# A change to a kernel

A Trainium2 kernel in raw Bass. Each change is traced through the code before it is run; then its result is given, and at the end why.

## The inputs

The reference program's inputs, by name, type and shape:

~~~text
x: float32 [16, 512, 128]
adj: int32 [16, 512, 512]
L0_gnn_weight: float32 [3, 128, 128]
L0_gnn_w_ih: float32 [384, 128]
L0_gnn_w_hh: float32 [384, 128]
L0_gnn_b_ih: float32 [384]
L0_gnn_b_hh: float32 [384]
L0_ffn_gamma: float32 [128]
L0_ffn_beta: float32 [128]
L0_ffn_Wr: float32 [128, 8]
L0_ffn_br: float32 [8]
L0_ffn_W1: float32 [8, 128, 256]
L0_ffn_b1: float32 [8, 256]
L0_ffn_W2: float32 [8, 256, 128]
L0_ffn_b2: float32 [8, 128]
L1_gnn_W: float32 [128, 128]
L1_gnn_a: float32 [256]
L1_ffn_W_fx: float32 [128, 512]
L1_ffn_b_fx: float32 [512]
L1_ffn_W_x: float32 [128, 512]
L1_ffn_b_x: float32 [512]
L1_ffn_W_slice: float32 [64, 64]
L1_ffn_b_slice: float32 [64]
L1_ffn_W_q: float32 [64, 64]
L1_ffn_W_k: float32 [64, 64]
L1_ffn_W_v: float32 [64, 64]
L1_ffn_W_out: float32 [512, 128]
L1_ffn_b_out: float32 [128]
L1_ffn_temperature: float32 [1, 8, 1, 1]
L2_gnn_W_msg: float32 [128, 128]
L2_gnn_W_upd: float32 [128, 128]
L2_gnn_bias: float32 [128]
L2_ffn_W_in: float32 [128, 644]
L2_ffn_conv_w: float32 [384, 4]
L2_ffn_conv_b: float32 [384]
L2_ffn_dt_bias: float32 [4]
L2_ffn_A_log: float32 [4]
L2_ffn_D: float32 [4]
L2_ffn_norm_w: float32 [256]
L2_ffn_W_out: float32 [256, 128]
L2_ffn_W_lin: float32 [128, 128]
L2_ffn_b_lin: float32 [128]
L3_gnn_Wq0: float32 [128, 128]
L3_gnn_bq0: float32 [128]
L3_gnn_Wk0: float32 [128, 128]
L3_gnn_bk0: float32 [128]
L3_gnn_Wv0: float32 [128, 128]
L3_gnn_bv0: float32 [128]
L3_gnn_Wq1: float32 [256, 128]
L3_gnn_bq1: float32 [128]
L3_gnn_Wk1: float32 [256, 128]
L3_gnn_bk1: float32 [128]
L3_gnn_Wv1: float32 [256, 128]
L3_gnn_bv1: float32 [128]
L3_gnn_Wout: float32 [384, 128]
L3_gnn_bout: float32 [128]
L3_ffn_attention_mask: float32 [8, 1, 1, 2048]
L3_ffn_wr: float32 [128, 1]
L3_ffn_br: float32 [1]
L3_ffn_w1: float32 [128, 512]
L3_ffn_b1: float32 [512]
L3_ffn_w2: float32 [512, 128]
L3_ffn_b2: float32 [128]
~~~

## The kernel

This version passes the check below. Parts that the changes do not touch are left out, as marked.

~~~python
from contextlib import ExitStack
import concourse.bass as bass
import numpy as np
from concourse import mybir
F32 = mybir.dt.float32
BF16 = mybir.dt.bfloat16
I32 = mybir.dt.int32
ALU = mybir.AluOpType
ACT = mybir.ActivationFunctionType
AX = mybir.AxisListType.X
P = 128
LANES = 2
D = 128
N = 512
T = N // P
# ... lines 16 to 21 stand in the diff
MI = MH * MD
TAPS = 4
AH, AD = 4, 32
# ... lines 25 to 27 left out
SCRATCH = 9216
# ... lines 29 to 55 left out
    at, out = 0, {}
# ... lines 57 to 62 left out
        self.eng, self.sem, self.n = eng, sem, 0
# ... lines 64 to 66 left out
    def wait(self):
        self.eng.wait_ge(self.sem, self.n)
def nth(k, b):
    return LANES * k + b + 1
def build(nc, x, adj, weights, raw, out, stop=99):
    graphs = x.shape[0]
    x_rows = x.rearrange("g (t p) d -> g p t d", p=P)
    adj_rows = adj.rearrange("g (t p) n -> g p t n", p=P)
# ... lines 75 to 80 left out
    with ctx:
        def sb(name, shape, dt=F32):
            return ctx.enter_context(nc.sbuf_tensor(name, shape, dt))
        def sem(name):
            return ctx.enter_context(nc.semaphore(name))
        weights_sb = sb("weights_sb", [P, w_cols])
# ... lines 87 to 92 stand in the diff
        ADJ = [sb(f"adj{b}", [P, T, N], I32) for b in range(LANES)]
        AF = [sb(f"adjf{b}", [P, T, N]) for b in range(LANES)]
        NM = [sb(f"nomask{b}", [P, T, N], BF16) for b in range(LANES)]
# ... lines 96 to 99 left out
        SC = [sb(f"scratch{b}", [P, SCRATCH]) for b in range(LANES)]
        PS = [[ctx.enter_context(nc.psum_tensor(f"ps{b}_{i}", [P, 512], F32)) for i in range(4)] for b in range(LANES)]
        def W(name, rows=P):
            a, n = w_at[name]
            return weights_sb[0:rows, a:a + n]
        def R(name, rows=P):
            a, n = raw_at[name]
            return SC[0][0:rows, a:a + n]
        def M(name, rows=P):
            a, n = made_at[name]
            return made_sb[0:rows, a:a + n]
        def cut(b, at, n, rows=P):
            return SC[b][0:rows, at:at + n]
        def ps(b, i, n=512, rows=P, at=0):
            return PS[b][i][0:rows, at:at + n]
        def tile(t, n=P):
            return slice(t * n, (t + 1) * n)
        def spread(ap, axis, shape):
            return ap.unsqueeze(axis).to_broadcast(shape)
        ident = W("ident")
# ... lines 120 to 126 left out
        F1_E, F1_EMX, F1_ES, F1_ER, F1_ET, F1_U = 7820, 8076, 8080, 8084, 8088, 8600
# ... lines 128 to 147 stand in the diff
                pe.matmul(ps(0, 0, 2), R("g1_wT"), R("g1_a"), start=True, stop=True)
# ... lines 149 to 159 left out
            def _(v):
# ... lines 161 to 185 left out
                v.wait_ge(prep_dve, 3)
                v.tensor_tensor(bs, bs, rtemp, ALU.mult)
                v.wait_ge(prep_act, 1)
                v.tensor_scalar(M("f2_nega"), M("f2_nega"), -1.0, None, ALU.mult)
            @block.scalar
            def _(act):
# ... lines 192 to 198 stand in the diff
            "h_ready", "h_back",
            "logit_psum", "half_gap", "gate_tanh", "gate_ready", "gT_psum", "gT_ready", "b2_psum", "b2_added", "hid_psum", "hid_ready", "y_psum", "combined",
# ... lines 201 to 204 left out
            "tv_ready", "sc_psum", "sc_shifted", "sc_exp", "sc_sum", "eT_psum", "eT_ready", "u_psum", "us_ready", "so_psum", "bout_added",
# ... lines 206 to 212 stand in the diff
        ]
        s = {name: sem(name) for name in names}
        first_sem, last_sem = s[names[0]].num, s[names[-1]].num
        assert last_sem - first_sem == len(names) - 1
        def turned(eng, b, layer, n):
# ... lines 218 to 237 stand in the diff
                        g = bass.ds(i * LANES + b, 1)
# ... lines 239 to 244 stand in the diff
                        return pe.matmul(o, lhsT, rhs, start=start, stop=stop, **k)
# ... lines 246 to 250 left out
                    def g0_messages(b, k):
                        if k == 0:
                            pe.wait_ge(s["xT_ready"], nth(G0, b))
# ... lines 254 to 257 left out
                            last = mm(ps(b, 1, D, P, t * D), h[:, tile(t)], W("g0_w")[:, tile(k)])
# ... lines 259 to 271 stand in the diff
                        for gate in range(2):
                            last = mm(ps(b, 2 + gate), W("g0_wih")[:, tile(gate)], ag, start=False)
                        last.then_inc(s["rz_psum"], 1)
                        mm(ps(b, 1), W("g0_wih")[:, tile(2)], ag).then_inc(s["n_psum"], 1)
                    def g0_back(b):
                        pe.wait_ge(s["h_ready"], nth(GNN0_STEPS - 1, b))
                        for t in range(T):
                            last = pe.transpose(ps(b, 0, P, P, t * P), XT[b][:, tile(t)], ident)
                        last.then_inc(s["h_back"], 1)
                    def f0_logits(b):
                        to_columns(b, F0)
                        pe.wait_ge(s["xT_ready"], nth(F0, b))
# ... lines 284 to 296 stand in the diff
                    def f0_hidden(b, e):
                        if e:
                            pe.wait_ge(s["hid_ready"], nth(e - 1, b))
                        for k in range(2):
                            last = mm(ps(b, k), W("f0_w1")[:, tile(2 * e + k)], XT[b][:, :])
# ... lines 302 to 310 stand in the diff
# ... lines 311 to 392 left out
                    def f1_mix(b):
# ... lines 394 to 399 left out
                        for h in range(SH):
                            half = SG * (h % 2)
# ... lines 402 to 420 left out
                    def g2_messages(b):
                        pe.wait_ge(s["h2_ready"], b + 1)
                        pe.wait_ge(s["adjf_ready"], b + 1)
# ... lines 424 to 428 left out
# ... lines 429 to 435 stand in the diff
# ... lines 436 to 441 left out
                    def f2_cumulate(b):
                        pe.wait_ge(s["da_ready"], b + 1)
# ... lines 444 to 451 stand in the diff
                        pe.wait_ge(s[f"cc_ready{b}"], 32)
                        pe.wait_ge(s["ac_ready"], b + 1)
# ... lines 454 to 488 stand in the diff
                                          start=k == 0, stop=k == 1)
                        pe.wait_ge(s["sq_ready"], b + 1)
# ... lines 491 to 493 left out
                        last.then_inc(s["ym_psum"], 1)
# ... lines 495 to 567 left out
                    def turns(f, *args):
                        for b in lanes:
# ... lines 570 to 584 stand in the diff
# ... lines 585 to 605 left out
                    if stop >= 6:
                        turns(f2_project)
# ... lines 608 to 616 stand in the diff
# ... lines 617 to 634 left out
                def _(act):
                    own = Steps(act, s["a_step"])
                    def f(o, a, func, **k):
                        return act.activation(o, a, func, **k)
                    def columns_out(b, k):
                        act.wait_ge(s["xT_psum"], nth(k, b))
                        if k == F0:
                            f(XT[b][:, :], ps(b, 0), ACT.Identity, scale=W("f0_gamma"), bias=W("f0_beta")).then_inc(s["xT_ready"], 1)
                        else:
                            f(XT[b][:, :], ps(b, 0), ACT.Copy).then_inc(s["xT_ready"], 1)
                    def g0_messages(b, k):
                        act.wait_ge(s["m_psum"], nth(k, b))
                        f(cut(b, G0_M, N), ps(b, 1), ACT.Copy).then_inc(s["m_ready"], 1)
                    def g0_gates(b, k):
                        act.wait_ge(s["rz_psum"], nth(k, b))
                        f(cut(b, G0_R, N), ps(b, 2), ACT.Sigmoid, bias=M("g0_brz")[:, 0:1]).then_inc(s["r_ready"], 1)
                        f(cut(b, G0_Z, N), ps(b, 3), ACT.Sigmoid, bias=M("g0_brz")[:, 1:2]).then_inc(s["z_ready"], 1)
                        act.wait_ge(s["u_ready"], nth(k, b))
                        f(cut(b, G0_U, N), cut(b, G0_U, N), ACT.Tanh, bias=W("g0_bih")[:, 2:3]).then_inc(s["n_ready"], 1)
# ... lines 654 to 660 left out
                    def f0_tanh(b):
                        act.wait_ge(s["half_gap"], b + 1)
                        th = cut(b, F0_TH, T * EXPERTS)
                        f(th, th, ACT.Tanh).then_inc(s["gate_tanh"], 1)
# ... lines 665 to 698 left out
                    def f1_attend(b):
# ... lines 700 to 703 left out
                        f(cut(b, F1_TV + N, N, SG), ps(b, 3, N, SG), ACT.Copy).then_inc(s["tv_ready"], 1)
                        act.wait_ge(s["sc_shifted"], b + 1)
                        e = cut(b, F1_E, PAIRS * SG)
                        f(e, e, ACT.Exp).then_inc(s["sc_exp"], 1)
                    def g2_project(b):
# ... lines 709 to 717 stand in the diff
                        for k in range(2):
# ... lines 719 to 741 stand in the diff
                    def g3_project(b, layer):
# ... lines 743 to 745 left out
                        for h in range(AH):
                            rows = slice(h * AD, (h + 1) * AD)
# ... lines 748 to 765 left out
                    def f3_hidden(b, k):
                        act.wait_ge(s["hid3_psum"], nth(k, b))
                        f(cut(b, F3_HID + k * N, N), ps(b, k % 2), ACT.Gelu_apprx_tanh, bias=W("f3_b1")[:, k:k + 1]).then_inc(s["hid3_ready"], 1)
                    def turns(g, *args):
                        for b in lanes:
# ... lines 771 to 782 stand in the diff
                        turns(columns_out, G1)
# ... lines 784 to 804 left out
                    if stop >= 6:
                        turns(columns_out, F2)
                        turns(f2_project)
# ... lines 808 to 815 stand in the diff
# ... lines 816 to 829 left out
                def _(v):
                    own = Steps(v, s["v_step"])
                    def tt(o, a, c, op):
                        return v.tensor_tensor(o, a, c, op)
                    def ts(o, a, s1, op0, s2=None, op1=ALU.bypass, **k):
                        return v.tensor_scalar(o, a, s1, s2, op0, op1, **k)
                    def stt(o, a, s1, c, op0, op1, **k):
                        return v.scalar_tensor_tensor(out=o, in0=a, scalar=s1, in1=c, op0=op0, op1=op1, **k)
                    def tiles(ap, n=T):
                        return ap.rearrange("p (t d) -> p t d", t=n)
                    def layernorm(b, n, src, column):
# ... lines 841 to 856 left out
                    def new_x(b, k, ins):
# ... lines 858 to 867 stand in the diff
                        v.wait_ge(s["aggr_psum"], nth(k, b))
                        v.tensor_copy(cut(b, G0_AG, N), ps(b, 1)).then_inc(s["aggr_ready"], 1)
                    def g0_gates(b, k):
# ... lines 871 to 879 left out
                        own(tt(r, r, z, ALU.mult))
                        own.wait()
# ... lines 882 to 888 stand in the diff
                        layernorm(b, 2, XN[b], F0)
                    def f0_gate(b):
# ... lines 891 to 898 left out
                        g4, e4 = (a.rearrange("p (t e f) -> p t e f", t=T, e=EXPERTS) for a in (gt, eq))
# ... lines 900 to 915 left out
                        stt(tiles(th), spread(sm, 2, [P, T, EXPERTS]), -0.5, tiles(lg), ALU.mult, ALU.add).then_inc(s["half_gap"], 1)
                    def f0_gate_end(b):
                        te = T * EXPERTS
                        sel, th, gate = cut(b, F0_SEL, te), cut(b, F0_TH, te), cut(b, F0_GATE, te)
                        v.wait_ge(s["gate_tanh"], b + 1)
# ... lines 921 to 935 stand in the diff
                        for t in range(T):
                            x = X[b][:, t, :]
                            last = stt(x, ps(b, 3 - e % 2, D, P, t * D), cut(b, F0_GATE + t * EXPERTS + e, 1), x, ALU.mult, ALU.add)
                        if e < EXPERTS - 1:
                            last.then_inc(s["combined"], 1)
# ... lines 941 to 1049 left out
                    def small(b, k):
                        return cut(b, F2_S + 16 * k, 16)
# ... lines 1052 to 1073 stand in the diff
                        vv, e, u, ln, d, z, q, dt, da = (small(b, k) for k in range(9))
                        v.wait_ge(s["dt_e"], b + 1)
                        ts(u, e, 1.0, ALU.add).then_inc(s["dt_u"], 1)
# ... lines 1077 to 1094 left out
                    def f2_turn(b):
                        dt = small(b, 7)
                        v.wait_ge(s["xs_T"], b + 1)
                        xd = cut(b, F2_XD, T * MI).rearrange("p (c h d) -> p c h d", c=T, h=MH)
# ... lines 1099 to 1102 left out
                        bb = cut(b, F2_BB, N).rearrange("p (c q n) -> p c q n", c=T, q=2)
                        b_rows = tiles(ps(b, 3))[:, :, 0:MS]
# ... lines 1105 to 1149 stand in the diff
                        own.wait()
                        tt(cut(b, F2_YG, 2 * N), cut(b, F2_YG, 2 * N), cut(b, F2_Z, 2 * N), ALU.mult).then_inc(s["yg_ready"], 1)
                    def f2_end(b):
                        v.wait_ge(s["ym_psum"], b + 1)
                        ts(small(b, 10)[:, 0:T], ps(b, 1, T), 1.0 / MI, ALU.mult, EPS, ALU.add).then_inc(s["ms_ready"], 1)
# ... lines 1155 to 1207 left out
                    def f3_end(b):
# ... lines 1209 to 1217 left out
                        last.then_inc(s["x_new"], 1)
                    def turns(g, *args):
                        for b in lanes:
                            g(b, *args)
# ... lines 1222 to 1239 stand in the diff
                                layernorm(b, 3, X[b], G1)
# ... lines 1241 to 1267 left out
                    if stop >= 6:
                        turns(f2_conv)
# ... lines 1270 to 1279 stand in the diff
                            if stop >= 7:
                                layernorm(b, 7, X[b], G3)
# ... lines 1282 to 1301 left out
                def _(g):
# ... lines 1303 to 1306 left out
                    def add_to_x(b, row, done):
                        g.tensor_tensor(X[b][:, :, :], X[b][:, :, :], spread(row, 1, [P, T, D]), ALU.add).then_inc(done, 1)
                    def f1_normalise(b, t):
                        sw = cut(b, F1_SW + t * N, N).rearrange("p (h g) -> p h g", g=SG)
                        g.wait_ge(s["sl_rsum"], nth(t, b))
                        g.tensor_tensor(sw, sw, spread(cut(b, F1_RI + t * SH, SH), 2, [P, SH, SG]), ALU.mult).then_inc(s["sw_ready"], 1)
# ... lines 1313 to 1318 stand in the diff
# ... lines 1319 to 1344 left out
                    if stop >= 6:
                        for b in lanes:
                            root(b, 6)
# ... lines 1348 to 1353 stand in the diff
# ... lines 1354 to 1371 left out
def lay_out(inputs):
    def rows(a, n=P):
# ... lines 1374 to 1419 left out
        at, width = columns_of(table)
# ... lines 1421 to 1439 left out
~~~

## The check

Each version is built for the chip and then run in the instruction-level simulator with its race detector on. The run must end, and the outputs must be finite and agree with the reference within bounds. A version can fail by a data race, a semaphore race, a deadlock, NaN or inf, wrong values, a read of memory that it has not written, or a refusal by the build. The simulator fills memory that was never written with NaN and refuses most reads of bytes that still belong to an earlier tile.

## Change 1, to the kernel above

~~~diff
--- before.py
+++ after.py
@@ -16,6 +16,7 @@
 EPS = 1e-5
 GNN0_STEPS = 3
 EXPERTS, EXPERT_H = 8, 256
+GATE_TURN = 4
 SH, SG, SD = 8, 64, 64
 PAIRS = SH // 2
 MH, MD, MS = 4, 64, 64
@@ -87,6 +88,7 @@
         made_sb = sb("made_sb", [P, made_cols])
         ident_big = sb("ident_big", [P, P], BF16)
         minus_half = sb("minus_half", [P, T])
+        XIN = [sb(f"x_in{b}", [P, T, D]) for b in range(LANES)]
         X = [sb(f"x{b}", [P, T, D]) for b in range(LANES)]
         XN = [sb(f"xn{b}", [P, T, 132]) for b in range(LANES)]
         XT = [sb(f"xT{b}", [P, N]) for b in range(LANES)]
@@ -128,20 +130,25 @@
         G2_UP, G2_DEG, G2_RD, G2_POS, G2_C, G2_O = 0, 512, 516, 520, 524, 528
         PAD = TAPS - 1
         CW = N + PAD + 1
-        F2_CIN, F2_XS, F2_CC, F2_Z, F2_XD, F2_BB, F2_GM, F2_MT, F2_CE, F2_XDD, F2_PV, F2_S = (
-            0, 1548, 3084, 3596, 4620, 5644, 6156, 6668, 7180, 7436, 7692, 7948)
-        F2_DD, F2_RE, F2_E, F2_YG, F2_SQ = 0, 512, 1024, 0, 4620
+        F2_CIN, F2_XS, F2_CC, F2_Z, F2_XD, F2_BB, F2_GM, F2_CE, F2_XDD, F2_S = (
+            0, 2048, 3840, 4352, 5376, 6400, 6912, 7424, 8192, 8960)
+        F2_E, F2_PV, F2_YG, F2_SQ = 0, 3072, 0, 5376
         G3_QZ, G3_K, G3_V, G3_P, G3_PT, G3_H, G3_MX, G3_SUM, G3_RI = 0, 2048, 2560, 3072, 5120, 7168, 8192, 8224, 8256
         G3_RING = 4
         G3_O = 3072
         F3_HID, F3_W, F3_CMP, F3_CNT, F3_SC, F3_Y = 0, 2048, 2056, 4616, 4640, 4650
         lanes = range(LANES)
-        loaded, prep_pe, prep_dve, prep_act = sem("weights_loaded"), sem("prep_pe"), sem("prep_dve"), sem("prep_act")
+        loaded, first_loaded = sem("weights_loaded"), sem("first_loaded")
+        prep_pe, prep_dve, prep_act = sem("prep_pe"), sem("prep_dve"), sem("prep_act")
         with nc.Block() as block:
             @block.sync
             def _(sp):
                 sp.dma_start(SC[0][:, 0:raw_cols], raw).then_inc(loaded, 16)
                 sp.dma_start(weights_sb[:, :], weights).then_inc(loaded, 16)
+                for b in lanes:
+                    sp.dma_start(XIN[b][:, :, :], x_rows[b]).then_inc(first_loaded, 16)
+                    sp.dma_start(ADJ[b][:, :, :], adj_rows[b]).then_inc(first_loaded, 16)
+                sp.wait_ge(first_loaded, 32 * LANES)
             @block.tensor
             def _(pe):
                 pe.wait_ge(loaded, 32)
@@ -192,7 +199,7 @@
                 act.wait_ge(loaded, 32)
                 act.activation(M("f2_nega"), R("f2_alog"), ACT.Exp).then_inc(prep_act, 1)
         names = [
-            "x_loaded0", "x_loaded1", "adj_loaded0", "adj_loaded1",
+            "next_loaded",
             "v_step", "g_step", "a_step",
             "x_new", "var_ready0", "var_ready1", "rstd_ready0", "rstd_ready1", "xn_ready", "xT_psum", "xT_ready", "masks_ready", "stored",
             "m_psum", "m_ready", "aggr_psum", "aggr_ready", "rz_psum", "n_psum", "r_ready", "z_ready", "u_ready", "n_ready",
@@ -206,7 +213,7 @@
             "adjf_ready", "h2_psum", "h2_ready", "upd_psum", "msg_psum",
             "xbc_psum", "dt_psum", "dt_v", "dt_e", "dt_u", "dt_ln", "xbc_ready", "zg_psum", "zg_ready", "conv_ready", "silu_ready", "cc_ready0", "cc_ready1",
             "da_ready", "ac_psum", "ac_ready", "xs_T", "xd_ready", "gt_psum", "gm_ready", "row_psum", "dd_ready", "re_ready", "e_ready",
-            "mt_ready", "st_psum", "pv_ready", "yt_psum", "yg_ready", "sq_ready", "ym_psum", "ms_ready", "rs_ready", "blin_added",
+            "ce_ready", "xdd_ready", "mt_ready", "st_psum", "pv_ready", "yt_psum", "yg_ready", "sq_ready", "ym_psum", "ms_ready", "rs_ready", "blin_added",
             "qkv_psum", "q_ready", "kv_ready", "qz_zero", "att_psum", "att_max", "att_exp", "att_rsum", "att_p", "pT_psum", "pT_even", "pT_odd",
             "pv_psum", "h3_ready", "g3_psum",
             "w3_psum", "w3_ready", "row3_psum", "scale3_ready", "hid3_psum", "hid3_ready", "y3_psum", "xn_added",
@@ -218,20 +225,24 @@
             eng.wait_ge(s["pT_odd" if n % 2 else "pT_even"], nth((layer * T * AH + n) // 2, b))
         G0, F0, G1, F1, G2, F2, G3, F3 = range(8)
         LN_OF = {G0: 0, F0: 2, G1: 3, F1: 4, G2: 5, F2: 6, G3: 7, F3: 8}
-        with nc.Fori(0, graphs // LANES) as i:
+        rounds = graphs // LANES
+        with nc.Fori(0, rounds) as i:
+            after = (i + 1) % rounds
             with nc.Block() as block:
                 @block.sync
                 def _(sp):
                     for b in lanes:
-                        g = bass.ds(i * LANES + b, 1)
-                        sp.dma_start(X[b][:, :, :], x_rows[g].rearrange("a p t d -> (a p) t d")).then_inc(s[f"x_loaded{b}"], 16)
+                        sp.wait_ge(s["x_new"], nth(0, b))
+                        g = bass.ds(after * LANES + b, 1)
+                        sp.dma_start(XIN[b][:, :, :], x_rows[g].rearrange("a p t d -> (a p) t d")).then_inc(s["next_loaded"], 16)
                     for b in lanes:
-                        g = bass.ds(i * LANES + b, 1)
-                        sp.dma_start(ADJ[b][:, :, :], adj_rows[g].rearrange("a p t n -> (a p) t n")).then_inc(s[f"adj_loaded{b}"], 16)
+                        sp.wait_ge(s["adjf_ready"], b + 1)
+                        g = bass.ds(after * LANES + b, 1)
+                        sp.dma_start(ADJ[b][:, :, :], adj_rows[g].rearrange("a p t n -> (a p) t n")).then_inc(s["next_loaded"], 16)
                     if stop >= 6:
                         for b in lanes:
                             c_rows = SC[b][MS:P, F2_XS + 2 * N:F2_XS + 3 * N]
-                            sp.wait_ge(s["silu_ready"], nth(0, b))
+                            sp.wait_ge(s["silu_ready"], 3 * b + 1)
                             sp.dma_start(cut(b, F2_CC, N, MS), c_rows).then_inc(s[f"cc_ready{b}"], 16)
                             sp.dma_start(SC[b][MS:P, F2_CC:F2_CC + N], c_rows).then_inc(s[f"cc_ready{b}"], 16)
                     for b in lanes:
@@ -239,6 +250,7 @@
                         sp.wait_ge(s["x_new"], nth(min(stop, 8) - 1, b))
                         sp.dma_start(out_rows[g].rearrange("a p t d -> (a p) t d"), X[b][:, :, :]).then_inc(s["stored"], 16)
                     sp.wait_ge(s["stored"], 16 * LANES)
+                    sp.wait_ge(s["next_loaded"], 32 * LANES)
                 @block.tensor
                 def _(pe):
                     def mm(o, lhsT, rhs, start=True, stop=True, **k):
@@ -259,13 +271,13 @@
                         last.then_inc(s["m_psum"], 1)
                         for gate in range(2):
                             mm(ps(b, 2 + gate), W("g0_whh")[:, tile(gate)], h[:, :], stop=False)
-                        mm(ps(b, 0), W("g0_whh")[:, tile(2)], h[:, :])
                         pe.wait_ge(s["m_ready"], nth(k, b))
                         if k == 0:
                             pe.wait_ge(s["masks_ready"], b + 1)
                         for t in range(T):
                             last = mm(ps(b, 1), cut(b, G0_M, N)[:, tile(t)], AF[b][:, t, :], start=t == 0, stop=t == T - 1)
                         last.then_inc(s["aggr_psum"], 1)
+                        mm(ps(b, 0), W("g0_whh")[:, tile(2)], h[:, :])
                     def g0_gates(b, k):
                         pe.wait_ge(s["aggr_ready"], nth(k, b))
                         ag = cut(b, G0_AG, N)
@@ -284,13 +296,16 @@
                         for t in range(T):
                             last = mm(ps(b, 3, EXPERTS, P, t * EXPERTS), XT[b][:, tile(t)], W("f0_wr"))
                         last.then_inc(s["logit_psum"], 1)
-                    def f0_bias(b):
+                    def f0_gate_columns(b):
                         pe.wait_ge(s["gate_ready"], b + 1)
+                        pe.wait_ge(s["combined"], nth(GATE_TURN - 2, b))
                         gate = cut(b, F0_GATE, T * EXPERTS)
                         for t in range(T):
                             last = pe.transpose(ps(b, 3, P, EXPERTS, t * P), gate[:, tile(t, EXPERTS)], ident)
                         last.then_inc(s["gT_psum"], 1)
+                    def f0_bias(b):
                         pe.wait_ge(s["gT_ready"], b + 1)
+                        pe.wait_ge(s["combined"], nth(GATE_TURN - 1, b))
                         for t in range(T):
                             last = mm(ps(b, 2, D, P, t * D), cut(b, F0_GATET, N, EXPERTS)[:, tile(t)], W("f0_b2", EXPERTS))
                         last.then_inc(s["b2_psum"], 1)
@@ -302,9 +317,13 @@
                         last.then_inc(s["hid_psum"], 1)
                     def f0_out(b, e):
                         pe.wait_ge(s["hid_ready"], nth(e, b))
-                        if e == 1:
+                        if e == 0:
+                            pe.wait_ge(s["half_gap"], b + 1)
+                        elif e == GATE_TURN:
+                            pe.wait_ge(s["gT_ready"], b + 1)
+                        elif e == GATE_TURN + 1:
                             pe.wait_ge(s["b2_added"], b + 1)
-                        if e >= 2:
+                        elif e >= 2:
                             pe.wait_ge(s["combined"], nth(e - 2, b))
                         for t in range(T):
                             for k in range(2):
@@ -429,7 +448,7 @@
                     def f2_project(b):
                         to_columns(b, F2)
                         pe.wait_ge(s["xT_ready"], nth(F2, b))
-                        for k in range(3):
+                        for k in (2, 0, 1):
                             mm(ps(b, 1 + k), W("f2_win")[:, tile(2 + k)], XT[b][:, :]).then_inc(s["xbc_psum"], 1)
                         for t in range(T):
                             last = mm(ps(b, 0, MH, P, t * MH), XT[b][:, tile(t)], W("f2_win")[:, 2 * MI + 2 * MS:])
@@ -444,8 +463,8 @@
                         mm(ps(b, 0, T * MH), W("tri"), cut(b, F2_S + 8 * 16, T * MH)).then_inc(s["ac_psum"], 1)
                     def f2_turn(b):
                         pe.wait_ge(s["zg_ready"], b + 1)
-                        pe.wait_ge(s["silu_ready"], nth(0, b))
-                        for k in range(3):
+                        for n, k in enumerate((2, 0, 1)):
+                            pe.wait_ge(s["silu_ready"], 3 * b + n + 1)
                             for c in range(T):
                                 last = pe.transpose(ps(b, 1 + k, P, P, c * P), cut(b, F2_XS + k * N, N)[:, tile(c)], ident)
                         last.then_inc(s["xs_T"], 1)
@@ -454,35 +473,41 @@
                         for c in range(T):
                             last = mm(ps(b, 0, P, P, c * P), cut(b, F2_XS + 2 * N, N, MS)[:, tile(c)], cut(b, F2_CC, N, MS)[:, tile(c)])
                         last.then_inc(s["gt_psum"], 1)
-                    def f2_rows(b, c):
-                        if c == 0:
-                            pe.wait_ge(s["xd_ready"], b + 1)
-                        else:
-                            pe.wait_ge(s["dd_ready"], nth(c - 1, b))
-                            pe.wait_ge(s["re_ready"], nth(c - 1, b))
-                        for h in range(MH):
-                            a = F2_S + 9 * 16 + c * MH + h
-                            last = pe.transpose(ps(b, 1, P, P, h * P), SC[b][:, a:a + 1].to_broadcast([P, P]), ident)
-                        last.then_inc(s["row_psum"], 1)
-                    def f2_chunk(b, c):
-                        pe.wait_ge(s["mt_ready"], nth(c, b))
-                        if c == 0:
-                            pe.wait_ge(s["gm_ready"], b + 1)
-                        else:
-                            pe.wait_ge(s["pv_ready"], nth(c - 1, b))
-                        for k in range(2):
-                            last = mm(ps(b, 0, P, P, k * P), cut(b, F2_BB, N)[:, tile(c)], cut(b, F2_XDD, MI)[:, tile(k)])
-                        last.then_inc(s["st_psum"], 1)
-                        for k in range(2):
-                            mm(ps(b, 2 + k, P, P, c * P), cut(b, F2_PV, MI)[:, tile(k)], cut(b, F2_CE, MI)[:, tile(k)], stop=False)
-                            for q in range(2):
-                                h = 2 * k + q
-                                last = mm(PS[b][2 + k][q * MD:(q + 1) * MD, tile(c)], cut(b, F2_XD, T * MI)[:, tile(c * MH + h, MD)],
-                                          cut(b, F2_MT, MH * P)[:, tile(h)], start=False, tile_position=(0, q * MD))
+                    def f2_rows(b):
+                        pe.wait_ge(s["xd_ready"], b + 1)
+                        for c in (1, 2, 3, 0):
+                            if c == 0:
+                                pe.wait_ge(s["gm_ready"], b + 1)
+                            for h in range(MH):
+                                a = F2_S + 9 * 16 + c * MH + h
+                                last = pe.transpose(ps(b, c, P, P, h * P), SC[b][:, a:a + 1].to_broadcast([P, P]), ident)
+                            last.then_inc(s["row_psum"], 1)
+                    def f2_states(b):
+                        pe.wait_ge(s["xdd_ready"], b + 1)
+                        for c in range(T - 1):
+                            for k in range(2):
+                                last = mm(ps(b, c // 2, P, P, c % 2 * MI + k * P), cut(b, F2_BB, N)[:, tile(c)],
+                                          cut(b, F2_XDD + c * MI, MI)[:, tile(k)])
+                            last.then_inc(s["st_psum"], 1)
+                    def f2_within(b):
+                        for c in range(T):
+                            if c % 2 == 0:
+                                pe.wait_ge(s["mt_ready"], 2 * b + c // 2 + 1)
+                            for k in range(2):
+                                for q in range(2):
+                                    h = c * MH + 2 * k + q
+                                    mm(PS[b][2 + k][q * MD:(q + 1) * MD, tile(c)], cut(b, F2_XD, T * MI)[:, tile(h, MD)],
+                                       cut(b, F2_E, T * N)[:, tile(h)], start=c == 0, stop=False, tile_position=(0, q * MD))
+                    def f2_across(b):
+                        pe.wait_ge(s["ce_ready"], b + 1)
+                        for c in range(1, T):
+                            pe.wait_ge(s["pv_ready"], (T - 1) * b + c)
+                            for k in range(2):
+                                last = mm(ps(b, 2 + k, P, P, c * P), cut(b, F2_PV + (c - 1) * MI, MI)[:, tile(k)],
+                                          cut(b, F2_CE + (c - 1) * MI, MI)[:, tile(k)], start=False, stop=c == T - 1)
                         last.then_inc(s["yt_psum"], 1)
                     def f2_out(b):
                         pe.wait_ge(s["yg_ready"], b + 1)
-                        pe.wait_ge(s["pv_ready"], nth(T - 1, b))
                         for t in range(T):
                             for k in range(2):
                                 last = mm(ps(b, 0, D, P, t * D), cut(b, F2_YG + k * N, N)[:, tile(t)], M("f2_wol")[:, tile(k)],
@@ -570,15 +595,24 @@
                             f(b, *args)
                     turns(to_columns, G0)
                     for k in range(GNN0_STEPS):
-                        turns(g0_messages, k)
-                        turns(g0_gates, k)
-                    turns(g0_back)
+                        for b in lanes:
+                            g0_messages(b, k)
+                            if k == GNN0_STEPS - 1 and b:
+                                g0_back(b - 1)
+                            g0_gates(b, k)
                     if stop >= 2:
-                        turns(f0_logits)
-                        turns(f0_hidden, 0)
-                        turns(f0_bias)
+                        f0_logits(0)
+                        f0_hidden(0, 0)
+                        g0_back(1)
+                        f0_logits(1)
+                        f0_hidden(1, 0)
+                    if stop >= 2:
                         for e in range(EXPERTS):
+                            if e == GATE_TURN:
+                                turns(f0_gate_columns)
                             turns(f0_out, e)
+                            if e == GATE_TURN:
+                                turns(f0_bias)
                             if e + 1 < EXPERTS:
                                 turns(f0_hidden, e + 1)
                     if stop >= 3:
@@ -608,9 +642,11 @@
                         turns(f2_gate)
                         turns(f2_cumulate)
                         turns(f2_turn)
-                        for c in range(T):
-                            turns(f2_rows, c)
-                            turns(f2_chunk, c)
+                        turns(f2_rows)
+                        for b in lanes:
+                            f2_states(b)
+                            f2_within(b)
+                        turns(f2_across)
                         turns(f2_out)
                     if stop >= 7:
                         for layer in range(2):
@@ -709,9 +745,11 @@
                         act.wait_ge(s["h2_psum"], b + 1)
                         f(XN[b][:, :, 0:D], ps(b, 1).rearrange("p (t d) -> p t d", t=T), ACT.Copy).then_inc(s["h2_ready"], 1)
                     def f2_project(b):
-                        for k in range(3):
-                            act.wait_ge(s["xbc_psum"], 3 * b + k + 1)
-                            last = f(cut(b, F2_CIN + k * CW + PAD, N), ps(b, 1 + k), ACT.Copy)
+                        for n, k in enumerate((2, 0, 1)):
+                            act.wait_ge(s["xbc_psum"], 3 * b + n + 1)
+                            f(cut(b, F2_CIN + k * CW + PAD, N), ps(b, 1 + k), ACT.Copy)
+                            tap = k * TAPS + TAPS - 1
+                            last = f(cut(b, F2_XS + k * N, N), ps(b, 1 + k), ACT.Identity, scale=W("f2_convw")[:, tap:tap + 1])
                         last.then_inc(s["xbc_ready"], 1)
                     def f2_gate(b):
                         act.wait_ge(s["zg_psum"], b + 1)
@@ -719,23 +757,24 @@
                             last = f(cut(b, F2_Z + k * N, N), ps(b, 1 + k), ACT.Silu)
                         last.then_inc(s["zg_ready"], 1)
                     def f2_silu(b):
-                        for k in range(3):
-                            act.wait_ge(s["conv_ready"], 3 * b + k + 1)
+                        for n, k in enumerate((2, 0, 1)):
+                            act.wait_ge(s["conv_ready"], 3 * b + n + 1)
                             xs = cut(b, F2_XS + k * N, N)
-                            last = f(xs, xs, ACT.Silu, bias=W("f2_convb")[:, k:k + 1])
-                        last.then_inc(s["silu_ready"], 1)
+                            f(xs, xs, ACT.Silu, bias=W("f2_convb")[:, k:k + 1]).then_inc(s["silu_ready"], 1)
                     def f2_softplus(b):
                         act.wait_ge(s["dt_v"], b + 1)
                         f(cut(b, F2_S + 16, 16), cut(b, F2_S + 16, 16), ACT.Exp).then_inc(s["dt_e"], 1)
                         act.wait_ge(s["dt_u"], b + 1)
                         f(cut(b, F2_S + 3 * 16, 16), cut(b, F2_S + 2 * 16, 16), ACT.Ln).then_inc(s["dt_ln"], 1)
-                    def f2_rows(b, c):
-                        act.wait_ge(s["row_psum"], nth(c, b))
-                        if c:
-                            act.wait_ge(s["pv_ready"], nth(c - 1, b))
-                        f(cut(b, F2_RE, N), ps(b, 1), ACT.Exp).then_inc(s["re_ready"], 1)
-                        act.wait_ge(s["dd_ready"], nth(c, b))
-                        f(cut(b, F2_E, N), cut(b, F2_DD, N), ACT.Exp).then_inc(s["e_ready"], 1)
+                    def f2_rows(b):
+                        for n, c in enumerate((1, 2, 3, 0)):
+                            act.wait_ge(s["row_psum"], T * b + n + 1)
+                            f(AF[b][:, c, :], ps(b, c), ACT.Exp).then_inc(s["re_ready"], 1)
+                    def f2_decays(b):
+                        act.wait_ge(s["dd_ready"], T * b + T)
+                        for q in range(2):
+                            e = cut(b, F2_E + 2 * q * N, 2 * N)
+                            f(e, e, ACT.Exp).then_inc(s["e_ready"], 1)
                     def f2_square(b):
                         act.wait_ge(s["yg_ready"], b + 1)
                         f(cut(b, F2_SQ, 2 * N), cut(b, F2_YG, 2 * N), ACT.Square).then_inc(s["sq_ready"], 1)
@@ -771,12 +810,14 @@
                             g(b, *args)
                     turns(columns_out, G0)
                     for k in range(GNN0_STEPS):
-                        turns(g0_messages, k)
-                        turns(g0_gates, k)
+                        for b in lanes:
+                            g0_messages(b, k)
+                            g0_gates(b, k)
                     if stop >= 2:
-                        turns(columns_out, F0)
-                        turns(f0_hidden, 0)
-                        turns(f0_tanh)
+                        for b in lanes:
+                            columns_out(b, F0)
+                            f0_hidden(b, 0)
+                            f0_tanh(b)
                         for e in range(1, EXPERTS):
                             turns(f0_hidden, e)
                     if stop >= 3:
@@ -808,8 +849,8 @@
                         turns(f2_gate)
                         turns(f2_silu)
                         turns(f2_softplus)
-                        for c in range(T):
-                            turns(f2_rows, c)
+                        turns(f2_rows)
+                        turns(f2_decays)
                         turns(f2_square)
                     if stop >= 7:
                         turns(columns_out, G3)
@@ -858,10 +899,8 @@
                         ins.then_inc(s["x_new"], 1)
                         v.wait_ge(s["x_new"], nth(k, b))
                     def g0_start(b):
-                        v.wait_ge(s[f"x_loaded{b}"], 16)
-                        layernorm(b, 0, X[b], G0)
+                        layernorm(b, 0, XIN[b], G0)
                     def g0_masks(b):
-                        v.wait_ge(s[f"adj_loaded{b}"], 16)
                         ts(AF[b][:, :, :], ADJ[b][:, :, :], 0, ALU.not_equal)
                         ts(NM[b][:, :, :], ADJ[b][:, :, :], 0, ALU.is_gt, 1.0, ALU.subtract).then_inc(s["masks_ready"], 1)
                     def g0_messages(b, k):
@@ -882,7 +921,7 @@
                         tt(h, u, r, ALU.add).then_inc(s["h_ready"], 1)
                     def g0_end(b):
                         v.wait_ge(s["h_back"], b + 1)
-                        new_x(b, 0, tt(X[b][:, :, :], X[b][:, :, :], tiles(ps(b, 0)), ALU.add))
+                        new_x(b, 0, tt(X[b][:, :, :], XIN[b][:, :, :], tiles(ps(b, 0)), ALU.add))
                     def f0_start(b):
                         layernorm(b, 1, X[b], None)
                         own.wait()
@@ -921,15 +960,18 @@
                         own(ts(th, th, 0.5, ALU.mult, 0.5, ALU.add))
                         own.wait()
                         tt(gate, th, sel, ALU.mult).then_inc(s["gate_ready"], 1)
-                    def f0_bias(b):
+                    def f0_gate_columns(b):
                         v.wait_ge(s["gT_psum"], b + 1)
                         v.tensor_copy(cut(b, F0_GATET, N, EXPERTS), ps(b, 3, N, EXPERTS)).then_inc(s["gT_ready"], 1)
+                    def f0_bias(b):
+                        v.wait_ge(s["combined"], nth(GATE_TURN, b))
                         v.wait_ge(s["b2_psum"], b + 1)
                         tt(X[b][:, :, :], X[b][:, :, :], tiles(ps(b, 2)), ALU.add).then_inc(s["b2_added"], 1)
                     def f0_combine(b, e):
                         v.wait_ge(s["y_psum"], nth(e, b))
                         if e == 0:
                             v.wait_ge(s["gate_ready"], b + 1)
+                        elif e == GATE_TURN + 1:
                             v.wait_ge(s["b2_added"], b + 1)
                         else:
                             v.wait_ge(s["combined"], nth(e - 1, b))
@@ -1052,22 +1094,18 @@
                     def f2_conv(b):
                         cin = cut(b, F2_CIN, 3 * CW).rearrange("p (k n) -> p k n", k=3)
                         v.memset(cin[:, :, 0:PAD], 0.0)
-                        v.memset(cut(b, F2_PV, MI), 0.0)
                         v.wait_ge(s["dt_psum"], b + 1)
                         own(tt(tiles(small(b, 0)), tiles(ps(b, 0, 16)), spread(W("f2_dtb"), 1, [P, T, MH]), ALU.add))
                         own.wait()
                         stt(small(b, 1), small(b, 0), -1.0, small(b, 0), ALU.mult, ALU.min).then_inc(s["dt_v"], 1)
                         v.wait_ge(s["xbc_ready"], b + 1)
-                        for tap in range(TAPS):
-                            for k in range(3):
+                        for tap in range(PAD):
+                            for k in (2, 0, 1):
                                 xs, w = cut(b, F2_XS + k * N, N), W("f2_convw")[:, k * TAPS + tap:k * TAPS + tap + 1]
-                                if tap == 0:
-                                    last = ts(xs, cin[:, k, tap:tap + N], w, ALU.mult)
-                                else:
-                                    last = stt(xs, cin[:, k, tap:tap + N], w, xs, ALU.mult, ALU.add)
-                                if tap == TAPS - 1:
+                                last = stt(xs, cin[:, k, tap:tap + N], w, xs, ALU.mult, ALU.add)
+                                if tap == PAD - 1:
                                     last.then_inc(s["conv_ready"], 1)
-                            if tap < TAPS - 1:
+                            if tap < PAD - 1:
                                 own(last)
                                 own.wait()
                     def f2_decay(b):
@@ -1105,45 +1143,46 @@
                         v.tensor_copy(bb, spread(b_rows, 2, [P, T, 2, MS])).then_inc(s["xd_ready"], 1)
                         v.wait_ge(s["gt_psum"], b + 1)
                         tt(tiles(cut(b, F2_GM, N)), tiles(ps(b, 0)), spread(W("tri"), 1, [P, T, P]), ALU.mult).then_inc(s["gm_ready"], 1)
-                    def f2_rows(b, c):
-                        v.wait_ge(s["re_ready"], nth(c, b))
-                        if c:
-                            v.wait_ge(s["e_ready"], nth(c - 1, b))
-                        for h in range(MH):
-                            a = F2_S + 9 * 16 + c * MH + h
-                            last = ts(cut(b, F2_DD + h * P, P), ps(b, 1, P, P, h * P), SC[b][:, a:a + 1], ALU.subtract, 0.0, ALU.min)
-                        last.then_inc(s["dd_ready"], 1)
-                    def f2_chunk(b, c):
-                        e = cut(b, F2_E, N)
-                        e4 = tiles(e, MH)
-                        v.wait_ge(s["e_ready"], nth(c, b))
-                        v.wait_ge(s["re_ready"], nth(c, b))
-                        if c == 0:
-                            v.wait_ge(s[f"cc_ready{b}"], 32)
-                            v.wait_ge(s["gm_ready"], b + 1)
-                        else:
-                            v.wait_ge(s["yt_psum"], nth(c - 1, b))
-                        ce = tiles(cut(b, F2_CE, MI), 2)
-                        re = tiles(cut(b, F2_RE, N), MH)
-                        for half in range(2):
-                            rows = slice(half * MS, (half + 1) * MS)
-                            cc = SC[b][rows, F2_CC + c * P:F2_CC + (c + 1) * P]
-                            tt(ce[rows, :, :], re[rows, half::2, :], spread(cc, 1, [MS, 2, P]), ALU.mult)
-                        xd = cut(b, F2_XD + c * MI, MI).rearrange("p (h d) -> p h d", h=MH)
-                        tt(cut(b, F2_XDD, MI).rearrange("p (h d) -> p h d", h=MH), xd, e4[:, :, P - 1:P].to_broadcast([P, MH, MD]), ALU.mult)
-                        tt(tiles(cut(b, F2_MT, N), MH), e4, spread(cut(b, F2_GM + c * P, P), 1, [P, MH, P]), ALU.mult).then_inc(s["mt_ready"], 1)
-                    def f2_state(b, c):
-                        v.wait_ge(s["yt_psum"], nth(c, b))
-                        for h in range(MH):
-                            half = h % 2
-                            rows = slice(half * MS, (half + 1) * MS)
-                            at = F2_PV + h // 2 * P + half * MD
-                            st = SC[b][rows, at:at + MD]
-                            last = stt(st, st, SC[b][rows, F2_RE + h * P + P - 1:F2_RE + h * P + P],
-                                       PS[b][0][rows, h // 2 * P + half * MD:h // 2 * P + half * MD + MD], ALU.mult, ALU.add)
-                        last.then_inc(s["pv_ready"], 1)
+                    def f2_rows(b):
+                        for n, c in enumerate((1, 2, 3, 0)):
+                            v.wait_ge(s["re_ready"], T * b + n + 1)
+                            for h in range(MH):
+                                a = F2_S + 9 * 16 + c * MH + h
+                                last = ts(cut(b, F2_E + (c * MH + h) * P, P), ps(b, c, P, P, h * P), SC[b][:, a:a + 1], ALU.subtract, 0.0, ALU.min)
+                            last.then_inc(s["dd_ready"], 1)
+                        own(v.memset(cut(b, F2_PV, (T - 1) * MI), 0.0))
+                    def f2_weigh(b):
+                        e = cut(b, F2_E, T * N)
+                        v.wait_ge(s["e_ready"], 2 * b + 2)
+                        n = (T - 1) * MH
+                        xd, xdd = (cut(b, at, n * MD).rearrange("p (h d) -> p h d", d=MD) for at in (F2_XD, F2_XDD))
+                        to_end = e.rearrange("p (h n) -> p h n", n=P)[:, 0:n, P - 1:P]
+                        tt(xdd, xd, to_end.to_broadcast([P, n, MD]), ALU.mult).then_inc(s["xdd_ready"], 1)
+                        v.wait_ge(s["xdd_ready"], b + 1)
+                        for q in range(2):
+                            e4 = cut(b, F2_E + 2 * q * N, 2 * N).rearrange("p (c h n) -> p c h n", c=2, h=MH)
+                            gm = cut(b, F2_GM + 2 * q * P, 2 * P).rearrange("p (c n) -> p c n", c=2)
+                            tt(e4, e4, spread(gm, 2, [P, 2, MH, P]), ALU.mult).then_inc(s["mt_ready"], 1)
+                    def f2_state(b):
+                        own.wait()
+                        for c in range(T - 1):
+                            v.wait_ge(s["st_psum"], (T - 1) * b + c + 1)
+                            if c:
+                                v.wait_ge(s["pv_ready"], (T - 1) * b + c)
+                            for half in range(2):
+                                rows = slice(half * MS, (half + 1) * MS)
+                                for k in range(2):
+                                    at = F2_PV + c * MI + k * P + half * MD
+                                    st = SC[b][rows, at:at + MD]
+                                    more = PS[b][c // 2][rows, c % 2 * MI + k * P + half * MD:c % 2 * MI + k * P + half * MD + MD]
+                                    if c == 0:
+                                        last = v.tensor_copy(st, more)
+                                    else:
+                                        h = 2 * k + half
+                                        last = stt(st, SC[b][rows, at - MI:at - MI + MD], AF[b][rows, c, h * P + P - 1:h * P + P], more, ALU.mult, ALU.add)
+                            last.then_inc(s["pv_ready"], 1)
                     def f2_finish(b):
-                        v.wait_ge(s["pv_ready"], nth(T - 1, b))
+                        v.wait_ge(s["yt_psum"], b + 1)
                         for k in range(2):
                             last = stt(cut(b, F2_YG + k * N, N), cut(b, F2_XS + k * N, N), W("f2_d")[:, k:k + 1], ps(b, 2 + k), ALU.mult, ALU.add)
                         own(last)
@@ -1222,18 +1261,27 @@
                     turns(g0_start)
                     turns(g0_masks)
                     for k in range(GNN0_STEPS):
-                        turns(g0_messages, k)
-                        turns(g0_gates, k)
-                    for b in lanes:
-                        g0_end(b)
-                        if stop >= 2:
-                            f0_start(b)
+                        for b in lanes:
+                            g0_messages(b, k)
+                            if k == GNN0_STEPS - 1 and b:
+                                g0_end(b - 1)
+                                if stop >= 2:
+                                    f0_start(b - 1)
+                            g0_gates(b, k)
                     if stop >= 2:
-                        turns(f0_gate)
-                        turns(f0_gate_end)
-                        turns(f0_bias)
+                        f0_gate(0)
+                        g0_end(1)
+                        f0_start(1)
+                        f0_gate_end(0)
+                        f0_gate(1)
+                        f0_gate_end(1)
                         for e in range(EXPERTS - 1):
+                            if e == GATE_TURN:
+                                turns(f0_gate_columns)
                             turns(f0_combine, e)
+                            if e == GATE_TURN:
+                                turns(f0_bias)
+                    if stop >= 2:
                         for b in lanes:
                             f0_combine(b, EXPERTS - 1)
                             if stop >= 3:
@@ -1270,10 +1318,9 @@
                         turns(f2_decay)
                         turns(f2_cumulate)
                         turns(f2_turn)
-                        for c in range(T):
-                            turns(f2_rows, c)
-                            turns(f2_chunk, c)
-                            turns(f2_state, c)
+                        turns(f2_rows)
+                        turns(f2_weigh)
+                        turns(f2_state)
                         turns(f2_finish)
                         for b in lanes:
                             f2_end(b)
@@ -1313,6 +1360,24 @@
                     def g2_adjacency(b):
                         g.wait_ge(s["aggr_psum"], nth(GNN0_STEPS - 1, b))
                         g.tensor_copy(AF[b][:, :, :], ADJ[b][:, :, :]).then_inc(s["adjf_ready"], 1)
+                    def f2_reading(b):
+                        g.wait_ge(s["re_ready"], T * b + T)
+                        g.wait_ge(s[f"cc_ready{b}"], 32)
+                        if b == 0:
+                            g.wait_ge(s["blin_added"], LANES)
+                        else:
+                            g.wait_ge(s["ce_ready"], b)
+                        re = AF[b][:, :, :].rearrange("p c (h n) -> p c h n", h=MH)
+                        for half in range(2):
+                            rows = slice(half * MS, (half + 1) * MS)
+                            cc = SC[b][rows, F2_CC + P:F2_CC + T * P].rearrange("p (c n) -> p c n", c=T - 1)
+                            ce = SC[b][rows, F2_CE:F2_CE + (T - 1) * MI].rearrange("p (c k n) -> p c k n", c=T - 1, k=2)
+                            own_half = g.tensor_tensor(ce, re[rows, 1:T, half::2, :], spread(cc, 2, [MS, T - 1, 2, P]), ALU.mult)
+                            if half == 0:
+                                own(own_half)
+                                own.wait()
+                            else:
+                                own_half.then_inc(s["ce_ready"], 1)
                     def g3_normalise(b, layer, n):
                         k = layer * T * AH + n
                         p = cut(b, G3_P + n % G3_RING * N, N)
@@ -1348,6 +1413,9 @@
                         for b in lanes:
                             g.wait_ge(s["xn_ready"], nth(F2, b))
                             add_to_x(b, W("f2_blin"), s["blin_added"])
+                        for b in lanes:
+                            f2_reading(b)
+                        g.wait_ge(s["ce_ready"], LANES)
                         for b in lanes:
                             g.wait_ge(s["ms_ready"], b + 1)
                             g.tensor_tensor(cut(b, F2_S + 11 * 16, T), cut(b, F2_S + 10 * 16, T), minus_half[:, :], ALU.pow).then_inc(s["rs_ready"], 1)
~~~

### Trace

1. Hunks in order.
- Constants: `GATE_TURN = 4`. New `XIN` per lane, [P,4,128] F32.
- F2 scratch offsets change. A preload on `first_loaded` is added.
- Names gain `next_loaded`, `ce_ready`, `xdd_ready`.
- Sync prefetches XIN and ADJ for round `(i + 1) % rounds`; the C-row wait becomes `3 * b + 1`.
- PE: the `g0_whh` matmul into ps0 moves; the gate transposes move to expert 4; lanes interleave; F2 becomes rows, states, within, across.
- ACT: last conv tap from PSUM, per-k silu, Exp into AF, two decays.
- DVE: XIN reads, three taps, `f2_rows`, `f2_weigh`, `f2_state`.
- GpSimd: `f2_reading` writes CE.

2. Preload and prefetch. Four DMAs give 64 on `first_loaded`, and `32 * LANES` = 64 is the full count. XIN is refilled after `x_new` ≥ b+1, which rides the add reading XIN; the layernorm read is earlier on the same chain. ADJ is refilled after `adjf_ready`, whose copy waits for `aggr_psum` 5+b, behind PE's `masks_ready` wait, so both mask reads precede it. `next_loaded` is only waited at 64. This closes.

3. Can the G0 interleave deadlock? In the last step PE runs messages(1,2) and raises `aggr_psum` to 6, then g0_back(0) waits `h_ready` 5. DVE raised that in gates(0,2). DVE then takes messages(1,2), g0_end(0), f0_start(0), gates(1,2). PE issues gates(1,2), f0_logits(0), hidden(0,0), g0_back(1) on `h_ready` 6. DVE's f0_gate(0) finds its logits, then g0_end(1) finds `h_back` 2. ACT's tanh(0) needs `half_gap` 1, already raised. No cycle. The moved ps0 matmul follows `h_ready` of the previous step, or `xT_ready` at step 0, so ps0 is free.

4. F0 banks. Expert 0 writes ps3 after `half_gap`, which follows the logit reads. Expert 1 writes ps2; expert 2 waits combined(0), expert 3 combined(1). At 4, the transposes wait `combined` nth(2,b) = 5+b, freeing ps3; out(4) waits `gT_ready`. Bias takes ps2 after combined(3), 7+b. DVE adds it after combined(4), and expert 5 waits `b2_added`. Expert 7 waits combined(5). Each write follows the reader of its bank. The F0 scratch offsets are left out, so aliasing of F0_GATET cannot be judged.

5. F2 map, in columns: CIN 0-1548, XS 2048-3584, CC 3840-4352, Z to 5376, XD to 6400, BB to 6912, GM to 7424, CE 7424-8192, XDD 8192-8960, S from 8960 using 192, ending at 9152 < 9216. E is 0-2048, over dead CIN. PV is 3072-3840, over XS k=2. Is XS k=2 still read when PV is cleared? Its readers are the transposes, the gt matmul and the two C DMAs. PE waits `cc_ready` 32 before gt, and DVE waits `gt_psum` before the memset. Closed.

6. Convolution. Tap 3 reads CIN from column 3, exactly the PSUM row, so ACT's Identity scaled by tap 3 is the same product. Taps 0 to 2 accumulate with `own.wait`. Order (2,0,1) agrees on `xbc_psum`, `conv_ready` and `silu_ready`; sync needs k=2, count 3b+1. Closed.

7. Rows. PE writes banks 1, 2, 3 after `xd_ready`, and bank 0 after `gm_ready`. ACT reads bank c, increments `re_ready` to 4b+n+1, and only then DVE reads it: two engines kept apart even for reads. E gets 16 blocks of 128. Decays wait `dd_ready` 4b+4, and weigh waits `e_ready` 2b+2. `to_end` is read for 12 heads before E is overwritten, with `xdd_ready` waited between.

8. GpSimd `f2_reading` uses SBUF operands only. For half 0 and 1 both inputs and the output start at partition 0 or 64; shape [64,3,2,128]. AF is ready by `re_ready`, CC by `cc_ready` 32. CE columns match PE's `(c - 1) * MI`. PE waits `ce_ready`. Closed.

9. Within and across. Only c=0 has start=True, per 64-partition half of banks 2 and 3. The Trainium skill on PSUM says that clears the whole bank on those quadrants, so c=1..3 overwrite first and across then adds onto set bits. Chunk 0 has no incoming state. The stop flag has no effect on the chip by the same page. Values agree.

10. States. PE writes `ps(b, c // 2, P, P, c % 2 * MI + k * P)`: c=0 is bank 0 columns 0-255, c=1 is bank 0 columns 256-511, c=2 is bank 1. Each c increments `st_psum`. DVE's `f2_state` for c=0 waits `st_psum` ≥ 3b+1 and copies from `PS[b][0]`. Does anything hold DVE back until PE has written c=1 into that bank? `own.wait()` covers only the memset; `xdd_ready`, `e_ready` and `mt_ready` come from other work. Does anything hold PE before c=1? The loop has no wait between its trips. So the DVE read of bank 0 and the PE writes of c=1 into it are unordered. The bytes are disjoint, but the Trainium skill's PSUM page puts the hazard on bank × quadrant, disjoint columns included, and asks for guards by bank. c=2 is in bank 1 and clean.

11. How likely to meet in time? DVE does two 1024-column products and lane 1's weigh before state(0), so lane 0 likely misses. In lane 1, PE does within(0) before states(1), while DVE does weigh(1) and state(0); the two arrive closer. Nothing in the code decides it.

12. Finish. DVE waits `yt_psum`; YG over E and SQ over XD follow PE's reads. f2_out writes bank 0 after `yg_ready`, behind the state reads. Closed.

13. Weighing. Counts, layout and arithmetic close. The one open place is bank 0 between PE's c=1 state matmuls and DVE's c=0 state copy. If the detector judges by bank and ordering it should report that; if it judges by bytes or by actual overlap, the kernel should pass. The forecast leans narrowly to the bank conflict.

Verdict before the run: it fails with a data race (chance of passing: 49 in 100).

### Result

The version failed with a data race.

~~~text
PsumBankConflict: PSUM bank conflict (core 0): DVE READ(ps0_0) and the earlier PE WRITE(ps0_0) both use PSUM bank 0, partitions 0-31, and nothing orders them: the earlier instruction is PE instruction #780 and engine DVE is only synchronized with PE instructions through #778.
Prior Instruction I-1149 :  PE Matmult out=[dt.float32@ps0_0_set+384:[[512, 128], [1, 128]]] in=[dt.float32@scratch0_set+8576:[[9216, 128], [1, 128]], dt.float32@scratch0_set+6528:[[9216, 128], [1, 128]]] start_tensor_calc=True stop_tensor_calc=True tile_size=(128, 128) tile_position=(0, 0)  update:S[st_psum]++1
Current Instruction I-3779 : DVE TensorCopy wait:S[st_psum]>=1 out=[dt.float32@scratch0_set+3072:[[9216, 64], [1, 64]]] in=[dt.float32@ps0_0_set:[[512, 64], [1, 64]]] 
~~~

## Trying a fix

Step 10 found it. The DVE TensorCopy waits `st_psum` >= 1, while Matmult I-1149, PE instruction #780, writes `ps0_0` from column 384, chunk 1's half; DVE is synchronized through #778. Chunk 0's copy must wait for both chunks' writes in its bank; lane 1 shares this line.

~~~diff
--- before.py
+++ after.py
@@ -1167,5 +1167,5 @@
                         own.wait()
                         for c in range(T - 1):
-                            v.wait_ge(s["st_psum"], (T - 1) * b + c + 1)
+                            v.wait_ge(s["st_psum"], (T - 1) * b + min(c // 2 * 2 + 2, T - 1))
                             if c:
                                 v.wait_ge(s["pv_ready"], (T - 1) * b + c)
~~~

The waits become 3b+2, 3b+2 and 3b+3, so each read of bank 0 follows all four state matmuls and bank 1 still waits for its own pair. PE takes no DVE wait between chunks 0 and 1, so no cycle arises, and lane 1's counts stay within its own three. What remains is anything hidden later: the accumulation in banks 2 and 3, whose chunk 0 columns never see a stop, and the finish. Those traced clean, so passing is likely. Chance of passing: 86 in 100.

The patched version passed the check.

The run confirms that the missing order is gone in both lanes and that no second fault showed; the patched version was not run on a chip. The patch cures the fault. Only chunk 0's wait changes, from 3b+1 to 3b+2, and it gives up the overlap of chunk 0's copy with chunk 1's state matmuls. A new bank layout in `f2_states` would not be enough by itself: banks 2 and 3 hold the outputs, so the three chunks have only banks 0 and 1, and two of them must share one. The other place to order the pair is on PE, with a wait for chunk 0's copy before chunk 1's state matmuls.

## Why change 1 failed

The rule comes from the message and from the Trainium skill's PSUM page: accesses by two engines to one bank × 32-partition quadrant must be ordered, even at disjoint columns. Before the change, each chunk's `f2_state` waited for `yt_psum`, raised after that chunk's state matmuls, and the next `f2_chunk` waited for `pv_ready` before writing bank 0 again.

On a chip, accesses that coincide raise `PSUM_COLLISION` and the reads mostly return wrong data, by the same page. Whether they coincide is not run: DVE has the weighing products to do first, which may let PE get past, but nothing guarantees it.

The trace in hindsight. Step 10 decided it, on exactly the pair that the message reports on lane 0.

The result settles the doubt left in step 13: for two engines in PSUM the checker judges by bank × 32-partition quadrant and ordering, not by bytes or actual overlap. Step 11, "lane 0 likely misses", was a guess about timing; the reported pair on lane 0 does not refute it, since the message speaks only of missing order. Step 3 on the moved ps0 matmul rested partly on left-out lines, and step 4 left the F0 scratch layout open.

To carry over. When a change packs several matmul results into one PSUM bank and lets another engine read the first while later ones are issued, check every write to the bank quadrants that the read touches, not just the bytes read: either the reader's wait covers that write, or the writer waits for the read.
